# A change to a kernel

A Trainium2 kernel in raw Bass. Each change is traced through the code before it is run; then its result is given, and at the end why.

## The inputs

The reference program's inputs, by name, type and shape:

~~~text
dense_ctx: float32 [1024, 16]
ids: int32 [1024, 39]
tbl_0: float32 [1250, 16]
tbl_1: float32 [12500, 16]
tbl_2: float32 [125000, 16]
tbl_3: float32 [1000, 16]
tbl_4: float32 [125000, 16]
tbl_5: float32 [1250, 16]
tbl_6: float32 [125000, 16]
tbl_7: float32 [1250, 16]
tbl_8: float32 [125000, 16]
tbl_9: float32 [1000, 16]
tbl_10: float32 [125000, 16]
tbl_11: float32 [1250, 16]
tbl_12: float32 [125000, 16]
tbl_13: float32 [125000, 16]
tbl_14: float32 [1250, 16]
tbl_15: float32 [1250, 16]
tbl_16: float32 [125000, 16]
tbl_17: float32 [1000, 16]
tbl_18: float32 [125000, 16]
tbl_19: float32 [1000, 16]
tbl_20: float32 [12500, 16]
tbl_21: float32 [1000, 16]
tbl_22: float32 [1000, 16]
tbl_23: float32 [125000, 16]
tbl_24: float32 [1250, 16]
tbl_25: float32 [125000, 16]
tbl_26: float32 [125000, 16]
tbl_27: float32 [12500, 16]
tbl_28: float32 [1250, 16]
tbl_29: float32 [1000, 16]
tbl_30: float32 [1250, 16]
tbl_31: float32 [125000, 16]
tbl_32: float32 [125000, 16]
tbl_33: float32 [1250, 16]
tbl_34: float32 [1250, 16]
tbl_35: float32 [1000, 16]
tbl_36: float32 [12500, 16]
tbl_37: float32 [12500, 16]
tbl_38: float32 [1250, 16]
W_top1: float32 [208, 512]
b_top1: float32 [512]
W_top2: float32 [512, 256]
b_top2: float32 [256]
W_top3: float32 [256, 1]
L0_rec_W0: float32 [1521, 128]
L0_rec_W1: float32 [2496, 128]
~~~

## The kernel

This version passes the check below. Lines that stand in the diff are not repeated here, as marked.

~~~python
from contextlib import ExitStack
import numpy as np
import concourse.bass as bass
from concourse import mybir
ALU = mybir.AluOpType
ACT = mybir.ActivationFunctionType
AX = mybir.AxisListType
F32 = mybir.dt.float32
F32R = mybir.dt.float32r
BF16 = mybir.dt.bfloat16
I32 = mybir.dt.int32
P = 128
BATCH, FIELDS, DIM, MAPS = 1024, 39, 16, 128
NEXT = MAPS // 2
DENSE, TOP1, TOP2 = 16, 512, 256
BLOCKS = BATCH // P
QUARTERS = 4
TILES = BLOCKS * QUARTERS
DT = DIM // QUARTERS
BANK = 512
COLS = DT * P
PAIR = 2
WIDE = PAIR * COLS
SHIFTS = FIELDS // 2 + 1
REP = 3
ROWS0 = REP * FIELDS
CH0 = -(-SHIFTS // REP)
CH1 = -(-FIELDS // 2)
PARTS = 3
# ... lines 30 to 65 stand in the diff
    for s in range(SHIFTS):
        for f in range(FIELDS):
            g = (f + s) % FIELDS
            a[s % REP * FIELDS + f, s // REP] = f * FIELDS + g
            if s:
                b[s % REP * FIELDS + f, s // REP] = g * FIELDS + f
    return a, b
def selections():
    sel = np.zeros((PARTS, FIELDS, SELS, P), np.float32)
    for s in range(SHIFTS):
        for f in range(FIELDS):
            for g in (f, (f + s) % FIELDS):
                sel[:, g, s // REP, s % REP * FIELDS + f] = 1
    for f in range(FIELDS):
        sel[:, f, CH0 + f // 2, f % 2 * NEXT:f % 2 * NEXT + NEXT] = 1
    return sel.reshape(PARTS * FIELDS, SELS, P)
def own_squares():
    fold = np.zeros((ROWS0, CH0, FIELDS), np.float32)
    for s in range(SHIFTS):
        for f in range(FIELDS):
            for g in {f, (f + s) % FIELDS}:
                fold[s % REP * FIELDS + f, s // REP, g] = -1 if s else 2
    return fold
def build(nc, ids, tables, sel_in, fold_in, w0a_in, w0b_in, w1_in, dense_in, top1_in, b1_in, top2_in, b2_in,
          top3_in, eye_in, out):
# ... lines 91 to 124 stand in the diff
        def sem(name):
# ... lines 126 to 131 stand in the diff
        hid = sb("hid", [P, RING, COLS])
        maps = sb("maps", [P, 2, QUARTERS, COLS])
        squares = sb("squares", [P, NSQ, WIDE])
        products = sb("products", [P, NKEPT, WIDE])
        zh = sb("zh", [P, NBUF, WIDE], F32R)
        zl = sb("zl", [P, NBUF, WIDE], F32R)
        wh = sb("wh", [P, SELS, MAPS], F32R)
        wl = sb("wl", [P, SELS, MAPS], F32R)
# ... lines 140 to 160 stand in the diff
        ids_loaded = sem("ids_loaded")
        w_loaded = sem("w_loaded")
        sel_loaded = sem("sel_loaded")
        top_loaded = sem("top_loaded")
# ... lines 165 to 170 stand in the diff
        filled = sem("filled")
        copied = sem("copied")
        squared = sem("squared")
        multiplied = sem("multiplied")
        rounded = sem("rounded")
        low_v = sem("low_v")
        low_p = sem("low_p")
        summed = sem("summed")
        hid_ready = sem("hid_ready")
        direct_ready = sem("direct_ready")
# ... lines 181 to 229 stand in the diff
        def _(pool):
            def gather(f):
                pool.indirect_dma_start(rows[:, f * DIM:(f + 1) * DIM], None, tables[f],
                                        bass.IndirectOffsetOnAxis(ap=ids_now[:, f:f + 1], axis=0)).then_inc(gathered, 16)
            def gather_share(tables_, n, of):
                k = len(tables_)
                for f in tables_[k * n // of:k * (n + 1) // of]:
                    gather(f)
            def slots_of(e, i):
                if e < 0:
                    return
                b, at = place_of(e)
                start = GATHER_FIRST if e >= head else per_block - head
                if at == start and b + 2 < BLOCKS:
                    pool.wait_ge(ids_loaded, 16 * (b + 3) + i * 16)
                    pool.wait_ge(split, 4 * (b + 1) + 2 + i * 4)
                s = e - LOW_LAG
                if kind_of(s) == "0":
                    pool.wait_ge(squared, through("steps0", s, i))
# ... lines 249 to 255 stand in the diff
                if at >= start and b + 2 < BLOCKS:
                    gather_share(range(FIRST_TABLES), at - start, per_block - start)
                if at < GATHER_REST and 0 <= b < BLOCKS - 1:
                    gather_share(range(FIRST_TABLES, FIELDS), at, GATHER_REST)
            pool.wait_ge(ids_loaded, 16)
            for f in range(FIELDS):
                gather(f)
            timeline(pool, slots_of)
        @block.vector
        def _(dve):
            rows_df = rows[:].rearrange("p (f d) -> p d f", d=DIM)
            def split_rows(n, b, i):
                if n == 0:
# ... lines 269 to 274 stand in the diff
                if n == 1:
                    ins = dve.tensor_tensor(rest[:], rows_df, parts[:, :, 0, :], ALU.subtract)
                if n == 2:
                    ins = dve.tensor_copy(parts[:, :, 1, :], rest[:])
                if n == 3:
# ... lines 280 to 312 stand in the diff
                for c in range(BLOCKS):
                    if last["0", QUARTERS * c + QUARTERS - 1] + SUM_LAG == e:
                        sum_dims(0, feat_d, NEXT, c, i, direct_ready, direct_feats)
                    if last["1", QUARTERS * c + QUARTERS - 1] + SUM_LAG == e:
                        sum_dims(1, feat_c, 0, c, i, cur_ready, cur_feats)
            dve.memset(feat_d[0:NEXT, :], 0.0).then_inc(setup_v, 1)
            w0h = wh[0:ROWS0, 0:CH0, :].rearrange("p c m -> p (c m)")
            w0l = wl[0:ROWS0, 0:CH0, :].rearrange("p c m -> p (c m)")
            w1h = wh[:, CH0:SELS, :].rearrange("p c m -> p (c m)")
            w1l = wl[:, CH0:SELS, :].rearrange("p c m -> p (c m)")
            dve.wait_ge(w_loaded, 64)
            dve.tensor_tensor(stage_w0a, stage_w0a, stage_w0b, ALU.add).then_inc(setup_v, 1)
# ... lines 325 to 332 stand in the diff
            dve.tensor_copy(w0h, stage_w0a)
            dve.tensor_copy(w1h, stage_w1).then_inc(setup_v, 1)
            dve.wait_ge(setup_v, 5)
            dve.tensor_tensor(w0l, stage_w0a, w0h.bitcast(F32), ALU.subtract)
            dve.tensor_tensor(w1l, stage_w1, w1h.bitcast(F32), ALU.subtract).then_inc(w_ready, 1)
# ... lines 338 to 368 stand in the diff
                act.wait_ge(summed, through("steps", last["0", tile], i))
                act.activation(hid[0:NEXT, tile % RING, :], a[0:NEXT], ACT.Relu)
                act.activation(hid[NEXT:P, tile % RING, :], a[0:NEXT], ACT.Relu).then_inc(hid_ready, 1)
                if tile >= QUARTERS and tile % QUARTERS == 0:
                    act.wait_ge(direct_feats, tile // QUARTERS + i)
                act.activation(maps[NEXT:P, 0, tile % QUARTERS, :], a[NEXT:P], ACT.Relu).then_inc(direct_ready, 1)
            def relu1(tile, i):
                act.wait_ge(summed, through("steps", last["1", tile], i))
# ... lines 377 to 385 stand in the diff
                    copy_out(e, i)
                for tile in range(TILES):
                    if last["0", tile] + RELU_LAG == e:
                        relu0(tile, i)
# ... lines 390 to 434 stand in the diff
            def product(e, i, low):
# ... lines 436 to 448 stand in the diff
                    ins.then_inc(summed, 1)
                    return
                if c == 0 and kind == "0" and tile == 2:
# ... lines 452 to 458 stand in the diff
                else:
                    pe.wait_ge(rounded, through("steps1", e, i))
                for n in chunks:
                    for w_ in (wh, wl):
# ... lines 463 to 473 stand in the diff
                ins = pe.matmul(acc[0][0:FIELDS, 0:MAPS], fold[:, c, :], stage_w0a[:, c * MAPS:(c + 1) * MAPS],
                                start=(c == 0), stop=(c == CH0 - 1))
# ... lines 476 to 504 stand in the diff
    nc = bacc.Bacc("TRN2", target_bir_lowering=False, num_devices=1)
    arrays = {}
    def given(name, a):
        a = np.ascontiguousarray(a)
        arrays[name] = a
        return nc.dram_tensor(name, a.shape, mybir.dt.from_np(a.dtype), kind="ExternalInput").ap()
    def rows_of(w, index):
        w = np.concatenate([w, np.zeros((1, w.shape[1]), w.dtype)])
        return w[index].reshape(index.shape[0], -1)
    w0 = np.asarray(inputs["L0_rec_W0"])
    w1 = np.asarray(inputs["L0_rec_W1"])
    a, b = pairs()
    w1_at = np.arange(CH1)[None, :] * P + np.arange(P)[:, None]
    w1_at[w1_at >= FIELDS * NEXT] = -1
    t1 = np.asarray(inputs["W_top1"])
    top1 = np.zeros((P, 2, TOP1), t1.dtype)
    top1[:, 0] = t1[NEXT:NEXT + MAPS]
    top1[NEXT:, 1] = t1[0:NEXT]
    top1[0:DENSE, 1] = t1[NEXT + MAPS:]
    args = [
        given("ids_dram", np.asarray(inputs["ids"]).reshape(BLOCKS, P, FIELDS)),
        [given(f"tbl_{f}_dram", np.asarray(inputs[f"tbl_{f}"])) for f in range(FIELDS)],
        given("sel_dram", selections().reshape(PARTS * FIELDS, SELS * P)),
        given("fold_dram", own_squares()),
# ... lines 529 to 535 stand in the diff
        given("b2_dram", np.asarray(inputs["b_top2"]).reshape(-1, P).T),
        given("top3_dram", np.asarray(inputs["W_top3"]).reshape(-1, P).T),
        given("eye_dram", np.eye(P, dtype=np.float32)),
        nc.dram_tensor("y_dram", (1, BATCH), F32, kind="ExternalOutput").ap(),
    ]
    build(nc, *args)
    r = run_bass_kernel_spmd(nc, [arrays], core_ids=[0])
    return r.results[0]["y_dram"].reshape(BATCH, 1)
~~~

## The check

Each version is built for the chip and then run in the instruction-level simulator with its race detector on. The run must end, and the outputs must be finite and agree with the reference within bounds. A version can fail by a data race, a semaphore race, a deadlock, NaN or inf, wrong values, a read of memory that it has not written, or a refusal by the build. The simulator fills memory that was never written with NaN and refuses most reads of bytes that still belong to an earlier tile.

## Change 1, to the kernel above

~~~diff
--- before.py
+++ after.py
@@ -30,36 +30,52 @@
 SELS = CH0 + CH1
 STEPS0 = -(-CH0 // PAIR)
 STEPS1 = CH1 // PAIR
-TILE_EVENTS = "110" * STEPS0 + "1T1"
-AHEAD = {"1": 0, "0": 2, "T": 3}
-POOL_LOW = (0,)
+BLOCK_EVENTS = ("1D0110110110DT1", "1D01101M10110DT1", "1D01N10110110DT1", "1D0110110110DT1")
+AHEAD = {"1": 0, "P": 0, "D": 0, "0": 2, "T": 3}
+LAYER1 = "1PD"
+TOWER = "MNY"
 RING = 4
 LOOK = 3
 PE_LOW_LAG = 1
 HEAD_EVENTS = [("T", 0), ("T", 1)] + [("0", 0)] * STEPS0 + [("0", 1)] * STEPS0 + [("T", 2)] + [("-", None)] * 4
+TAIL_EVENTS = [("-", None)] * 6 + [(k, BLOCKS - 1) for k in TOWER]
 SLOTS = 3
 NBUF = 7
 NSQ = 4
-NKEPT = 2
+NKEPT = 4
+STORE_LAG = 2
+LEAD = 4
 LOW_LAG = 1
 RELU_LAG = 3
 SUM_LAG = RELU_LAG + 2
-GATHER_FIRST, FIRST_TABLES = 21, 29
+GATHER_FIRST, FIRST_TABLES = 21, 30
 GATHER_REST = 13
 SPLIT_AT = 16
 def plan():
     events, done = [], {}
-    def add(kind, tile):
-        if tile is None or tile < TILES:
-            n = done.get((kind, tile), 0)
-            done[kind, tile] = n + 1
-            events.append((kind, tile, PAIR * n))
+    def add(kind, at):
+        if kind in AHEAD and at >= TILES:
+            return
+        if kind in TOWER and at < 0:
+            kind = "-"
+        layer = "1" if kind in LAYER1 else kind
+        n = done.get((layer, at), 0)
+        done[layer, at] = n + 1
+        events.append((kind, at, PAIR * n))
     for kind, tile in HEAD_EVENTS:
         add(kind, tile)
     for t in range(TILES):
-        for kind in TILE_EVENTS:
-            add(kind, t + AHEAD[kind])
+        for kind in BLOCK_EVENTS[t % QUARTERS]:
+            add(kind, t // QUARTERS - 1 if kind in TOWER else t + AHEAD[kind])
+    for kind, b in TAIL_EVENTS:
+        add(kind, b)
     return events
+def spread_steps():
+    found = set()
+    for kinds in BLOCK_EVENTS:
+        steps = [k for k in kinds if k in LAYER1]
+        found |= {n for n, k in enumerate(steps) if k == "D"}
+    return sorted(found)
 def pairs():
     a = -np.ones((ROWS0, CH0), np.int64)
     b = -np.ones((ROWS0, CH0), np.int64)
@@ -91,34 +107,40 @@
     events = plan()
     n_ev = len(events)
     head = len(HEAD_EVENTS)
-    per_tile = len(TILE_EVENTS)
-    per_block = QUARTERS * per_tile
-    tile_at = [head + per_tile * t for t in range(TILES - max(AHEAD.values()))]
+    per_block = sum(map(len, BLOCK_EVENTS))
+    block_at = [head + per_block * b for b in range(BLOCKS)]
     KR = PARTS * FIELDS
-    counted = {"fills": "T01p", "steps": "01p", "copies": "T", "steps0": "0", "steps1": "1p",
-               "kept": "p", "low_v": "1", "low_p": "0p"}
-    def by_pool(e):
-        return events[e][0] == "0" or (events[e][0] == "1" and e >= head and
-                                       (e - head) % per_tile in POOL_LOW and (e - head) // per_tile < len(tile_at))
+    SPREAD = spread_steps()
+    FIELDS_STEP = 2 * PAIR
+    NF = FIELDS_STEP * len(SPREAD)
+    counted = {"fills": "T01P" + TOWER, "slots": "T01P" + TOWER, "steps": "01PD", "copies": "T", "steps0": "0",
+               "steps1": LAYER1, "kept": "PD", "low_v": "1", "low_p": "0PD"}
     upto = {}
     for name, kinds in counted.items():
         n, upto[name] = 0, []
-        for e, (kind, _, _) in enumerate(events):
-            n += ("p" if kind == "1" and by_pool(e) else kind) in kinds
+        for kind, _, _ in events:
+            n += kind in kinds
             upto[name].append(n)
-    a_block = {name: to[tile_at[2 * QUARTERS]] - to[tile_at[QUARTERS]] for name, to in upto.items()}
+    a_block = {name: to[block_at[2]] - to[block_at[1]] for name, to in upto.items()}
+    assert not (a_block["slots"] % SLOTS or a_block["steps"] % NBUF or a_block["steps0"] % NSQ or a_block["kept"] % NKEPT)
     def through(name, e, i):
         return upto[name][e] + i * a_block[name]
     first, last = {}, {}
     for e, (kind, tile, c) in enumerate(events):
-        first.setdefault((kind, tile), e)
-        last[kind, tile] = e
+        layer = "1" if kind in LAYER1 else kind
+        first.setdefault((layer, tile), e)
+        last[layer, tile] = e
     def buf(e):
         return (upto["steps"][e] - 1) % NBUF
     def sq(e):
         return (upto["steps0"][e] - 1) % NSQ
     def kept(e):
         return (upto["kept"][e] - 1) % NKEPT
+    def slot_of(e):
+        return slot[(upto["slots"][e] - 1) % SLOTS]
+    def user_before(e, name, back):
+        n = upto[name][e] - back
+        return None if n < 1 else upto[name].index(n)
     with ExitStack() as ctx:
         def sb(name, shape, dt=F32):
             return ctx.enter_context(nc.sbuf_tensor(name, shape, dt))
@@ -126,6 +148,8 @@
             return ctx.enter_context(nc.semaphore(name))
         ids_now = sb("ids_now", [P, FIELDS], I32)
         rows = sb("rows", [P, FIELDS * DIM])
+        rows_kept = sb("rows_kept", [P, DIM, NF])
+        xrows = sb("xrows", [NF, RING, COLS])
         rest = sb("rest", [P, DIM, FIELDS])
         parts = sb("parts", [P, DIM, PARTS, FIELDS], BF16)
         xparts = sb("xparts", [KR, RING, COLS], BF16)
@@ -140,21 +164,22 @@
         sel = sb("sel", [KR, SELS, P], BF16)
         fold = sb("fold", [ROWS0, CH0, FIELDS])
         eye = sb("eye", [P, P], BF16)
-        feat_c = sb("feat_c", [P, BATCH])
-        feat_d = sb("feat_d", [P, BATCH])
+        eye_f = sb("eye_f", [P, P])
+        feat_c = sb("feat_c", [P, P])
+        feat_d = sb("feat_d", [P, P])
+        act1 = sb("act1", [P, TOP1 // P, P])
+        act2 = sb("act2", [P, TOP2 // P, P])
         top1 = sb("top1", [P, 2, TOP1])
         top2 = sb("top2", [P, TOP1 // P, TOP2])
         top3 = sb("top3", [P, TOP2 // P])
         b1 = sb("b1", [P, TOP1 // P])
         b2 = sb("b2", [P, TOP2 // P])
         y_row = sb("y_row", [1, BATCH])
-        stage_sel = sb("stage_sel", [KR, SELS * P])
+        x_dram = nc.dram_tensor("x_dram", (RING, 2, NF // 2, COLS), F32, kind="Internal").ap()
+        stage_sel = maps[:].rearrange("p a q c -> p (a q c)")[0:KR, 0:SELS * P]
         stage_w1 = squares[:].rearrange("p a c -> p (a c)")[:, 0:CH1 * MAPS]
         stage_w0a = squares[:].rearrange("p a c -> p (a c)")[0:ROWS0, CH1 * MAPS:SELS * MAPS]
-        stage_w0b = maps[:].rearrange("p a q c -> p (a q c)")[0:ROWS0, 0:CH0 * MAPS]
-        stage_eye = maps[:].rearrange("p a q c -> p (a q c)")[:, CH0 * MAPS:CH0 * MAPS + P]
-        act1 = squares[:].rearrange("p a c -> p (a c)").rearrange("p (m n) -> p m n", m=TOP1 // P)
-        act2 = maps[:].rearrange("p a q c -> p (a q c)")[:, 0:TOP2 // P * BATCH].rearrange("p (m n) -> p m n", m=TOP2 // P)
+        stage_w0b = products[:, 0, 0:CH0 * MAPS][0:ROWS0]
         psum = ctx.enter_context(nc.psum_tensor("psum", [P, 8, BANK], F32))
         slot = [psum[:, PAIR * s:PAIR * s + PAIR, :] for s in range(SLOTS)]
         acc = [psum[:, SLOTS * PAIR + s, :] for s in range(2)]
@@ -165,6 +190,9 @@
         gathered = sem("gathered")
         split = sem("split")
         setup_v = sem("setup_v")
+        spread = [sem(f"spread{n}") for n in range(NKEPT)]
+        x_stored = sem("x_stored")
+        dense_loaded = sem("dense_loaded")
         folded = sem("folded")
         w_ready = sem("w_ready")
         sel_ready = sem("sel_ready")
@@ -181,49 +209,88 @@
         cur_ready = sem("cur_ready")
         direct_feats = sem("direct_feats")
         cur_feats = sem("cur_feats")
-        top1_mm = sem("top1_mm")
         top1_act = sem("top1_act")
-        top2_mm = sem("top2_mm")
         top2_act = sem("top2_act")
-        top3_mm = sem("top3_mm")
         y_ready = sem("y_ready")
         stored = sem("stored")
         block = ctx.enter_context(nc.Block())
         loop_from, loop_to = 1, BLOCKS - 2
         def timeline(engine, slots_of):
-            for e in range(-LOOK, tile_at[QUARTERS * loop_from]):
+            for e in range(-max(LOOK, LEAD), block_at[loop_from]):
                 slots_of(e, 0)
             with engine.Fori(0, loop_to - loop_from) as i:
-                for e in range(tile_at[QUARTERS * loop_from], tile_at[QUARTERS * (loop_from + 1)]):
+                for e in range(block_at[loop_from], block_at[loop_from + 1]):
                     slots_of(e, i)
-            for e in range(tile_at[QUARTERS * loop_to], n_ev + SUM_LAG + 4):
+            for e in range(block_at[loop_to], n_ev + SUM_LAG):
                 slots_of(e, 0)
+        def wait_low(engine, e, i):
+            if events[e][0] == "1":
+                engine.wait_ge(low_v, through("low_v", e, i))
+            else:
+                engine.wait_ge(low_p, through("low_p", e, i))
+        def spreads(e):
+            return sum(events[x][0] == "D" and kept(x) == kept(e) for x in range(e + 1))
         def kind_of(e):
             return events[e][0] if 0 <= e < n_ev else None
         def place_of(e):
             return (e - head) // per_block, (e - head) % per_block
         @block.sync
         def _(sp):
-            def load_ids(b):
-                sp.dma_start(ids_now[:], ids[b]).then_inc(ids_loaded, 16)
-            load_ids(0)
+            def spread_x(e, i):
+                _, tile, c = events[e]
+                was = user_before(e, "kept", NKEPT)
+                if was is not None:
+                    wait_low(sp, was, i)
+                if isinstance(i, int):
+                    sp.wait_ge(x_stored, 32 * (tile + 1))
+                row = FIELDS_STEP * SPREAD.index(c // PAIR)
+                for half in range(2):
+                    src = x_dram[tile % RING, half, row // 2:row // 2 + PAIR, :]
+                    sp.dma_start(products[half * NEXT:half * NEXT + NEXT, kept(e), :].rearrange("p (n c) -> p n c", n=PAIR),
+                                 src.partition_broadcast(NEXT)).then_inc(spread[kept(e)], 16)
+            def store_x(e, i):
+                tile = events[e][1]
+                sp.wait_ge(copied, through("copies", e, i))
+                for half in range(2):
+                    if half and not isinstance(i, int):
+                        sp.wait_ge(x_stored, 32 * tile + i * (32 * QUARTERS))
+                    sp.dma_start(x_dram[tile % RING, half], xrows[half * (NF // 2):(half + 1) * (NF // 2), tile % RING, :]).then_inc(x_stored, 16)
+            def load_ids(b, i):
+                src = ids[b] if isinstance(i, int) else ids[bass.ds(b + i, 1)].rearrange("a p f -> (a p) f")
+                sp.dma_start(ids_now[:], src).then_inc(ids_loaded, 16)
+            def load_dense(b, i):
+                src = dense_in[b] if isinstance(i, int) else dense_in[bass.ds(b + i, 1)].rearrange("a d n -> (a d) n")
+                sp.dma_start(feat_d[0:DENSE, :], src).then_inc(dense_loaded, 16)
+            def slots_of(e, i):
+                b, at = place_of(e)
+                if kind_of(e + LEAD) == "D":
+                    spread_x(e + LEAD, i)
+                if kind_of(e - STORE_LAG) == "T":
+                    store_x(e - STORE_LAG, i)
+                if e >= head and at == GATHER_FIRST - 3 and b + 2 < BLOCKS:
+                    sp.wait_ge(gathered, (b + 2) * (16 * FIELDS) + i * (16 * FIELDS))
+                    load_ids(b + 2, i)
+                if kind_of(e - 1) == "M" and events[e - 1][1] + 1 < BLOCKS:
+                    sp.wait_ge(filled, through("fills", e - 1, i))
+                    load_dense(events[e - 1][1] + 1, i)
+            load_ids(0, 0)
             sp.dma_start(stage_w0a, w0a_in).then_inc(w_loaded, 16)
             sp.dma_start(stage_w0b, w0b_in).then_inc(w_loaded, 16)
             sp.dma_start(fold[:], fold_in).then_inc(w_loaded, 16)
             sp.dma_start(stage_w1, w1_in).then_inc(w_loaded, 16)
-            sp.dma_start(stage_sel[:], sel_in).then_inc(sel_loaded, 16)
-            sp.dma_start(stage_eye, eye_in).then_inc(sel_loaded, 16)
+            sp.dma_start(stage_sel, sel_in).then_inc(sel_loaded, 16)
+            sp.dma_start(eye_f[:], eye_in).then_inc(sel_loaded, 16)
             sp.dma_start(top1[:], top1_in).then_inc(top_loaded, 16)
             sp.dma_start(top2[:], top2_in).then_inc(top_loaded, 16)
             sp.dma_start(top3[:], top3_in).then_inc(top_loaded, 16)
             sp.dma_start(b1[:], b1_in).then_inc(top_loaded, 16)
             sp.dma_start(b2[:], b2_in).then_inc(top_loaded, 16)
             sp.wait_ge(setup_v, 1)
-            sp.dma_start(feat_d[0:DENSE, :], dense_in).then_inc(top_loaded, 16)
-            with sp.Fori(1, BLOCKS) as b:
-                sp.wait_ge(gathered, b * (16 * FIELDS))
-                sp.dma_start(ids_now[:], ids[bass.ds(b, 1)].rearrange("a p f -> (a p) f")).then_inc(ids_loaded, 16)
-            sp.wait_ge(y_ready, 2)
+            load_dense(0, 0)
+            sp.wait_ge(gathered, 16 * FIELDS)
+            load_ids(1, 0)
+            timeline(sp, slots_of)
+            sp.wait_ge(y_ready, BLOCKS)
             sp.dma_start(out, y_row[:]).then_inc(stored, 16)
             sp.wait_ge(stored, 16)
         @block.gpsimd
@@ -249,7 +316,7 @@
                     k, q, w = buf(s), sq(s), COLS * min(PAIR, CH0 - events[s][2])
                     pool.tensor_tensor(zl[0:ROWS0, k, 0:w], squares[0:ROWS0, q, 0:w],
                                        zh[0:ROWS0, k, 0:w].bitcast(F32), ALU.subtract).then_inc(low_p, 1)
-                if kind_of(s) == "1" and by_pool(s):
+                if kind_of(s) in ("P", "D"):
                     pool.wait_ge(rounded, through("steps1", s, i))
                     pool.tensor_tensor(zl[:, buf(s), :], products[:, kept(s), :], zh[:, buf(s), :].bitcast(F32),
                                        ALU.subtract).then_inc(low_p, 1)
@@ -269,6 +336,10 @@
                     dve.wait_ge(gathered, 16 * FIELDS * (b + 1) + i * (16 * FIELDS))
                     if b > 0:
                         dve.wait_ge(filled, through("fills", first["T", QUARTERS * b - 1], i))
+                    for k, step in enumerate(SPREAD):
+                        to = rows_kept[:].rearrange("p d (h n) -> p d n h", h=2)[:, :, k * PAIR:(k + 1) * PAIR, :]
+                        src = rows_df[:, :, step * FIELDS_STEP:(step + 1) * FIELDS_STEP]
+                        dve.tensor_copy(to, src.rearrange("p d (n h) -> p d n h", h=2))
                     ins = dve.tensor_copy(parts[:, :, 0, :], rows_df)
                 else:
                     dve.wait_ge(split, 4 * b + n + i * 4)
@@ -280,33 +351,37 @@
                     ins = dve.tensor_tensor(parts[:, :, 2, :], rest[:], parts[:, :, 1, :], ALU.subtract)
                 ins.then_inc(split, 1)
             def multiply(e, i):
-                _, tile, c = events[e]
+                kind, tile, c = events[e]
                 if c == 0:
                     dve.wait_ge(hid_ready, tile + 1 + i * QUARTERS)
-                dve.wait_ge(filled, through("fills", e, i))
-                s = to = slot[e % SLOTS]
-                if by_pool(e):
-                    to = products[:, kept(e), :].rearrange("p (a b) -> p a b", a=PAIR)
-                    if upto["kept"][e] > NKEPT:
-                        was = max(x for x in range(e) if upto["kept"][x] == upto["kept"][e] - NKEPT and by_pool(x)
-                                  and events[x][0] == "1")
-                        dve.wait_ge(low_p, through("low_p", was, i))
-                dve.tensor_tensor(to, s, hid[:, tile % RING:tile % RING + 1, :].to_broadcast([P, PAIR, COLS]),
+                to = products[:, kept(e), :].rearrange("p (a b) -> p a b", a=PAIR)
+                if kind == "D":
+                    src = to
+                    dve.wait_ge(spread[kept(e)], 32 * spreads(e) + i * (32 * a_block["kept"] // NKEPT))
+                else:
+                    src = slot_of(e)
+                    dve.wait_ge(filled, through("fills", e, i))
+                    if kind == "1":
+                        to = src
+                    elif user_before(e, "kept", NKEPT) is not None:
+                        wait_low(dve, user_before(e, "kept", NKEPT), i)
+                dve.tensor_tensor(to, src, hid[:, tile % RING:tile % RING + 1, :].to_broadcast([P, PAIR, COLS]),
                                   ALU.mult).then_inc(multiplied, 1)
             def low(e, i):
                 dve.wait_ge(rounded, through("steps1", e, i))
-                dve.tensor_tensor(zl[:, buf(e), :], slot[e % SLOTS].rearrange("p a b -> p (a b)"),
+                dve.tensor_tensor(zl[:, buf(e), :], slot_of(e).rearrange("p a b -> p (a b)"),
                                   zh[:, buf(e), :].bitcast(F32), ALU.subtract).then_inc(low_v, 1)
             def sum_dims(which, feat, lo, b, i, ready, feats):
                 dve.wait_ge(ready, QUARTERS * (b + 1) + i * QUARTERS)
-                to = feat[lo:P, b * P:b * P + P] if isinstance(i, int) else feat[lo:P, bass.ds(b * P + i * P, P)]
-                dve.tensor_reduce(to, maps[lo:P, which].rearrange("p q (d b) -> p b (q d)", d=DT),
+                if b > 0:
+                    dve.wait_ge(filled, through("fills", first["M", b - 1], i))
+                dve.tensor_reduce(feat[lo:P, :], maps[lo:P, which].rearrange("p q (d b) -> p b (q d)", d=DT),
                                   AX.X, ALU.add).then_inc(feats, 1)
             def slots_of(e, i):
                 b, at = place_of(e)
-                if kind_of(e) == "1":
+                if kind_of(e) in ("1", "P", "D"):
                     multiply(e, i)
-                if kind_of(e - LOW_LAG) == "1" and not by_pool(e - LOW_LAG):
+                if kind_of(e - LOW_LAG) == "1":
                     low(e - LOW_LAG, i)
                 if e >= head and b + 1 < BLOCKS and SPLIT_AT <= at < SPLIT_AT + 4:
                     split_rows(at - SPLIT_AT, b + 1, i)
@@ -325,8 +400,8 @@
             dve.wait_ge(setup_v, 2)
             dve.tensor_scalar(stage_w0a, stage_w0a, 0.5, None, ALU.mult).then_inc(setup_v, 1)
             dve.wait_ge(sel_loaded, 32)
-            dve.tensor_copy(sel[:].rearrange("p s m -> p (s m)"), stage_sel[:])
-            dve.tensor_copy(eye[:], stage_eye).then_inc(sel_ready, 1)
+            dve.tensor_copy(sel[:].rearrange("p s m -> p (s m)"), stage_sel)
+            dve.tensor_copy(eye[:], eye_f[:]).then_inc(sel_ready, 1)
             dve.wait_ge(folded, 1)
             dve.tensor_copy(stage_w0a[0:FIELDS, 0:MAPS], acc[0][0:FIELDS, 0:MAPS]).then_inc(setup_v, 1)
             dve.wait_ge(setup_v, 4)
@@ -338,31 +413,29 @@
             for n in range(4):
                 split_rows(n, 0, 0)
             timeline(dve, slots_of)
-            for n in range(2):
-                dve.wait_ge(top3_mm, n + 1)
-                dve.tensor_copy(y_row[:, n * BANK:(n + 1) * BANK], psum[0:1, 4 + n, :]).then_inc(y_ready, 1)
         @block.scalar
         def _(act):
             def copy_out(e, i):
                 act.wait_ge(filled, through("fills", e, i))
-                src = slot[e % SLOTS][0:KR, 0, :].bitcast(BF16)[:, 0:COLS]
-                act.copy(xparts[:, events[e][1] % RING, :], src).then_inc(copied, 1)
+                src = slot_of(e)[0:KR, 0, :].bitcast(BF16)[:, 0:COLS]
+                act.copy(xparts[:, events[e][1] % RING, :], src)
+                act.copy(xrows[:, events[e][1] % RING, :], slot_of(e)[0:NF, 1, :]).then_inc(copied, 1)
             def square(e, i):
                 act.wait_ge(filled, through("fills", e, i))
-                if upto["steps0"][e] > NSQ:
-                    was = max(x for x in range(e) if upto["steps0"][x] == upto["steps0"][e] - NSQ and events[x][0] == "0")
-                    act.wait_ge(low_p, through("low_p", was, i))
+                was = user_before(e, "steps0", NSQ)
+                if was is not None:
+                    wait_low(act, was, i)
                 if upto["steps"][e] > NBUF:
                     act.wait_ge(summed, through("steps", e, i) - NBUF)
                 n = min(PAIR, CH0 - events[e][2])
-                src = slot[e % SLOTS][0:ROWS0, 0:n, :].rearrange("p a b -> p (a b)")
+                src = slot_of(e)[0:ROWS0, 0:n, :].rearrange("p a b -> p (a b)")
                 act.activation(squares[0:ROWS0, sq(e), 0:n * COLS], src, ACT.Square)
                 act.activation(zh[0:ROWS0, buf(e), 0:n * COLS], src, ACT.Square).then_inc(squared, 1)
             def round_high(e, i):
                 act.wait_ge(multiplied, through("steps1", e, i))
                 if upto["steps"][e] > NBUF:
                     act.wait_ge(summed, through("steps", e, i) - NBUF)
-                src = products[:, kept(e), :] if by_pool(e) else slot[e % SLOTS].rearrange("p a b -> p (a b)")
+                src = slot_of(e).rearrange("p a b -> p (a b)") if kind_of(e) == "1" else products[:, kept(e), :]
                 act.copy(zh[:, buf(e), :], src).then_inc(rounded, 1)
             def relu0(tile, i):
                 a = acc[(tile + 1) % 2]
@@ -377,9 +450,29 @@
                 if tile >= QUARTERS and tile % QUARTERS == 0:
                     act.wait_ge(cur_feats, tile // QUARTERS + i)
                 act.activation(maps[:, 1, tile % QUARTERS, :], acc[tile % 2], ACT.Relu).then_inc(cur_ready, 1)
+            def copy_y(e, b, i):
+                to = y_row[:, b * P:(b + 1) * P] if isinstance(i, int) else y_row[:, bass.ds(b * P + i * P, P)]
+                act.copy(to, slot_of(e)[0:1, 1, 0:P]).then_inc(y_ready, 1)
+            def tower(e, i):
+                kind, b, _ = events[e]
+                act.wait_ge(filled, through("fills", e, i))
+                if kind == "M":
+                    for m in range(TOP1 // P):
+                        ins = act.activation(act1[:, m, :], slot_of(e)[:, 0, m * P:(m + 1) * P], ACT.Relu, bias=b1[:, m:m + 1])
+                    ins.then_inc(top1_act, 1)
+                    if b > 0:
+                        copy_y(e, b - 1, i)
+                if kind == "N":
+                    for m in range(TOP2 // P):
+                        ins = act.activation(act2[:, m, :], slot_of(e)[:, 0, m * P:(m + 1) * P], ACT.Relu, bias=b2[:, m:m + 1])
+                    ins.then_inc(top2_act, 1)
+                if kind == "Y":
+                    copy_y(e, b, i)
             def slots_of(e, i):
-                if kind_of(e) == "1":
+                if kind_of(e) in ("1", "P", "D"):
                     round_high(e, i)
+                if kind_of(e) in ("M", "N", "Y"):
+                    tower(e, i)
                 if kind_of(e) == "0":
                     square(e, i)
                 if kind_of(e) == "T":
@@ -390,45 +483,72 @@
                     if last["1", tile] + RELU_LAG == e:
                         relu1(tile, i)
             act.wait_ge(w_ready, 1)
+            act.wait_ge(top_loaded, 5 * 16)
             timeline(act, slots_of)
-            act.wait_ge(top_loaded, 6 * 16)
-            for n in range(2):
-                for m in range(TOP1 // P):
-                    act.wait_ge(top1_mm, n * (TOP1 // P) + m + 1)
-                    act.activation(act1[:, m, n * BANK:(n + 1) * BANK], psum[:, n * 4 + m, :], ACT.Relu,
-                                   bias=b1[:, m:m + 1]).then_inc(top1_act, 1)
-            for n in range(2):
-                for m in range(TOP2 // P):
-                    act.wait_ge(top2_mm, n * (TOP2 // P) + m + 1)
-                    act.activation(act2[:, m, n * BANK:(n + 1) * BANK], psum[:, n * 2 + m, :], ACT.Relu,
-                                   bias=b2[:, m:m + 1]).then_inc(top2_act, 1)
         @block.tensor
         def _(pe):
+            def third_layer(e, b, i):
+                pe.wait_ge(top2_act, b + 1 + i)
+                for q in range(TOP2 // P):
+                    ins = pe.matmul(slot_of(e)[0:1, 1, 0:P], top3[:, q:q + 1], act2[:, q, :],
+                                    start=(q == 0), stop=(q == TOP2 // P - 1))
+                return ins
             def fill(e, i):
                 kind, tile, c = events[e]
-                uses = [x for x in range(e % SLOTS, e, SLOTS) if events[x][0] != "-"]
-                if uses:
-                    was = uses[-1]
-                    if events[was][0] == "T":
+                was = user_before(e, "slots", SLOTS)
+                if was is not None:
+                    of, b = events[was][:2]
+                    if of == "T":
                         pe.wait_ge(copied, through("copies", was, i))
-                    elif events[was][0] == "0":
+                    elif of == "0":
                         pe.wait_ge(squared, through("steps0", was, i))
-                    elif by_pool(was):
+                    elif of == "P":
                         pe.wait_ge(multiplied, through("steps1", was, i))
+                    elif of == "M" and b == 0:
+                        pe.wait_ge(top1_act, 1)
+                    elif of == "M":
+                        pe.wait_ge(y_ready, b + i)
+                    elif of == "N":
+                        pe.wait_ge(top2_act, b + 1 + i)
                     else:
                         pe.wait_ge(low_v, through("low_v", was, i))
-                to = slot[e % SLOTS]
+                to = slot_of(e)
+                if kind == "Y":
+                    third_layer(e, tile, i).then_inc(filled, 1)
+                    return
+                if kind == "M":
+                    if tile > 0:
+                        third_layer(e, tile - 1, i)
+                    pe.wait_ge(dense_loaded, 16 * (tile + 1) + i * 16)
+                    pe.wait_ge(direct_feats, tile + 1 + i)
+                    pe.wait_ge(cur_feats, tile + 1 + i)
+                    for m in range(TOP1 // P):
+                        for q, f in enumerate((feat_c, feat_d)):
+                            ins = pe.matmul(to[:, 0, m * P:(m + 1) * P], top1[:, q, m * P:(m + 1) * P], f[:],
+                                            start=(q == 0), stop=(q == 1))
+                    ins.then_inc(filled, 1)
+                    return
+                if kind == "N":
+                    pe.wait_ge(top1_act, tile + 1 + i)
+                    for m in range(TOP2 // P):
+                        for q in range(TOP1 // P):
+                            ins = pe.matmul(to[:, 0, m * P:(m + 1) * P], top2[:, q, m * P:(m + 1) * P], act1[:, q, :],
+                                            start=(q == 0), stop=(q == TOP1 // P - 1))
+                    ins.then_inc(filled, 1)
+                    return
                 if kind == "T":
                     pe.wait_ge(split, 4 * (tile // QUARTERS) + 4 + i * 4)
                     flat = to[0:KR, 0, :].bitcast(BF16)
                     for d in range(DT):
                         src = parts[:, tile % QUARTERS * DT + d, :, :].rearrange("p r f -> p (r f)")
-                        ins = pe.transpose(flat[:, d * P:(d + 1) * P], src, eye[:])
+                        pe.transpose(flat[:, d * P:(d + 1) * P], src, eye[:])
+                    for d in range(DT):
+                        ins = pe.transpose(to[0:NF, 1, d * P:(d + 1) * P], rows_kept[:, tile % QUARTERS * DT + d, :], eye_f[:])
                     ins.then_inc(filled, 1)
                     return
                 if kind == "0" and c == 0:
                     pe.wait_ge(copied, through("copies", first["T", tile], i))
-                m, s, end = (P, CH0 + c, SELS) if kind == "1" else (ROWS0, c, CH0)
+                m, s, end = (ROWS0, c, CH0) if kind == "0" else (P, CH0 + c, SELS)
                 for n in range(min(PAIR, end - s)):
                     ins = pe.matmul(to[0:m, n, :], sel[:, s + n, 0:m], xparts[:, tile % RING, :], start=True, stop=True)
                 ins.then_inc(filled, 1)
@@ -436,13 +556,10 @@
                 kind, tile, c = events[e]
                 k = buf(e)
                 r, w, end = (ROWS0, c, CH0) if kind == "0" else (P, CH0 + c, SELS)
-                a = acc[(tile + 1 - int(kind)) % 2]
+                a = acc[(tile + 1) % 2] if kind == "0" else acc[tile % 2]
                 chunks = range(min(PAIR, end - w))
                 if low:
-                    if by_pool(e):
-                        pe.wait_ge(low_p, through("low_p", e, i))
-                    else:
-                        pe.wait_ge(low_v, through("low_v", e, i))
+                    wait_low(pe, e, i)
                     for n in chunks:
                         ins = pe.matmul(a, wh[0:r, w + n, :], zl[0:r, k, n * COLS:(n + 1) * COLS],
                                         start=False, stop=(w + n == end - 1))
@@ -452,7 +569,7 @@
                     pe.wait_ge(direct_ready, 1)
                 if c == 0 and kind == "0" and tile >= 3:
                     pe.wait_ge(cur_ready, tile - 2 + i * QUARTERS)
-                if c == 0 and kind == "1":
+                if c == 0 and kind in LAYER1:
                     pe.wait_ge(direct_ready, min(tile + 2, TILES) + i * QUARTERS)
                 if kind == "0":
                     pe.wait_ge(squared, through("steps0", e, i))
@@ -463,11 +580,11 @@
                         pe.matmul(a, w_[0:r, w + n, :], zh[0:r, k, n * COLS:(n + 1) * COLS],
                                   start=(c == 0 and n == 0 and w_ is wh), stop=False)
             def slots_of(e, i):
-                if kind_of(e) in ("0", "1"):
+                if kind_of(e) in ("0", "1", "P", "D"):
                     product(e, i, low=False)
-                if kind_of(e + LOOK) in ("T", "0", "1"):
+                if kind_of(e + LOOK) in ("T", "0", "1", "P", "M", "N", "Y"):
                     fill(e + LOOK, i)
-                if kind_of(e - PE_LOW_LAG) in ("0", "1"):
+                if kind_of(e - PE_LOW_LAG) in ("0", "1", "P", "D"):
                     product(e - PE_LOW_LAG, i, low=True)
             pe.wait_ge(setup_v, 3)
             for c in range(CH0):
@@ -476,29 +593,8 @@
             ins.then_inc(folded, 1)
             pe.wait_ge(sel_ready, 1)
             pe.wait_ge(w_ready, 1)
+            pe.wait_ge(top_loaded, 5 * 16)
             timeline(pe, slots_of)
-            pe.wait_ge(top_loaded, 6 * 16)
-            pe.wait_ge(direct_feats, BLOCKS)
-            pe.wait_ge(cur_feats, BLOCKS)
-            for n in range(2):
-                for m in range(TOP1 // P):
-                    for q, f in enumerate((feat_c, feat_d)):
-                        ins = pe.matmul(psum[:, n * 4 + m, :], top1[:, q, m * P:(m + 1) * P],
-                                        f[:, n * BANK:(n + 1) * BANK], start=(q == 0), stop=(q == 1))
-                    ins.then_inc(top1_mm, 1)
-            for n in range(2):
-                pe.wait_ge(top1_act, (n + 1) * (TOP1 // P))
-                for m in range(TOP2 // P):
-                    for q in range(TOP1 // P):
-                        ins = pe.matmul(psum[:, n * 2 + m, :], top2[:, q, m * P:(m + 1) * P],
-                                        act1[:, q, n * BANK:(n + 1) * BANK], start=(q == 0), stop=(q == TOP1 // P - 1))
-                    ins.then_inc(top2_mm, 1)
-            for n in range(2):
-                pe.wait_ge(top2_act, (n + 1) * (TOP2 // P))
-                for q in range(TOP2 // P):
-                    ins = pe.matmul(psum[0:1, 4 + n, :], top3[:, q:q + 1], act2[:, q, n * BANK:(n + 1) * BANK],
-                                    start=(q == 0), stop=(q == TOP2 // P - 1))
-                ins.then_inc(top3_mm, 1)
 def kernel(**inputs):
     import concourse.bacc as bacc
     from concourse.bass_utils import run_bass_kernel_spmd
@@ -529,7 +625,7 @@
         given("w0a_dram", rows_of(w0, a)),
         given("w0b_dram", rows_of(w0, b)),
         given("w1_dram", rows_of(w1, w1_at)),
-        given("dense_dram", np.asarray(inputs["dense_ctx"]).T),
+        given("dense_dram", np.asarray(inputs["dense_ctx"]).reshape(BLOCKS, P, DENSE).transpose(0, 2, 1)),
         given("top1_dram", top1),
         given("b1_dram", np.asarray(inputs["b_top1"]).reshape(-1, P).T),
         given("top2_dram", np.asarray(inputs["W_top2"]).reshape(-1, P, TOP2).transpose(1, 0, 2)),
~~~

### Trace

1. The hunks, in order.
 - Constants and `plan`: new event strings with "D" and tower events M, N, Y. `NKEPT` goes from 2 to 4.
 - Counters: "slots" is added, and slots rotate by `slot_of`. `user_before` is added.
 - Buffers: `rows_kept`, `xrows`, `eye_f`, `x_dram`, smaller `feat_c`/`feat_d`, own `act1`/`act2`. Staging moves onto `maps` and `products`.
 - Semaphores: `spread[0..3]`, `x_stored`, `dense_loaded`. The `top*_mm` semaphores go.
 - SP: `spread_x`, `store_x`, `load_ids` and `load_dense` on the timeline.
 - Pool: low parts for P and D.
 - DVE: `rows_kept` copies, and D multiplies in `products`.
 - ACT: an `xrows` copy, `tower`, `copy_y`.
 - PE: fp32 transposes into bank 1 of the T slot, tower matmuls, the third layer. The old tail goes.
 - Host: `dense_dram` per block.

2. The plan by hand. `CH0`=7, `CH1`=20, `STEPS0`=4, `STEPS1`=10. The four strings hold 15, 16, 16 and 15 events, so `per_block`=62, and the head has 15. Each string has ten layer-1 events with D at step numbers 1 and 8, so `SPREAD`=[1, 8] and `NF`=8. Per block there are 4 T + 16 "0" + 32 "1" + M + N = 54 slots (54 % 3 = 0), 56 steps (% 7 = 0), 16 steps0 (% 4 = 0) and 8 kept (% 4 = 0). The new assert holds.

3. Field mapping of D. Is the broadcast in the selection's order? A step covers chunks 2k and 2k+1, so fields 4k to 4k+3, and field f sits on partitions f%2*64. `rows_kept` uses "(h n)" with h the parity, and the store splits halves 0..3 and 4..7. `spread_x` takes rows 2k..2k+1 of each half, k now being the step's index in `SPREAD`, and broadcasts to 64 partitions. The order agrees.

4. Space and staging. SBUF changes per partition are +512 (`rows_kept`), +8192 (`xrows`), +512 (`eye_f`), +2048 and +1024 (`act1`, `act2`), +8192 (`products`), -13824 (`stage_sel`), -7168 (feats): net -512 bytes. `stage_sel` needs 3456 of the 4096 elements of `maps`. `stage_w0b` lies in `products` slot 0; the first `spread_x` into it follows `sp.wait_ge(copied, ...)`, and ACT starts only after `act.wait_ge(w_ready, 1)`, so DVE has read the stage.

5. T events. `to[0:NF, 1, ...]` is fp32 from fp32 `rows_kept` with `eye_f`, 512 columns of one bank. `eye_f` is covered by `sel_loaded` 32, then `sel_ready`. Rewriting `rows_kept` waits `filled` for the last T of the previous block. Legal and ordered.

6. `x_stored`. Can a wait be met by other increments? At SP slot 12, `spread_x` for tile 0 waits `32 * (tile + 1)` = 32. `store_x` has by then issued T0 and T1 (slots 2 and 3), four DMAs of 16 each. Counts from T1 can fill the 32 while half 1 of T0 is in flight. The Trainium skill's DMA page says two DMAs in flight on one semaphore allow exactly that, and that completion is not FIFO per issuing engine. The in-loop form has the same shape: half 0 is issued before `sp.wait_ge(x_stored, 32 * tile + ...)`. This is a possible fault, open to how the detector treats DMAs issued by one engine.

7. `spread[n]`. Each carries one pair of DMAs; the next pair on the same `kept` waits for `low_p` of the D four back, which follows the DVE wait. Waits of 32, 64, ... meet exact totals. Closed.

8. The tower inside the loop. `loop_from, loop_to = 1, BLOCKS - 2`, so the body is traced from block 1's events and runs five trips, for blocks 1 to 5. In `plan`, a tower event gets `t // QUARTERS - 1`; for t = 4..7 that is 0. So the M traced in the loop has tile 0 as a Python number on all five trips, and i carries the rest.

9. Which lines are decided by that number? In PE `fill`, `if tile > 0: third_layer(e, tile - 1, i)` is false when traced, so the loop holds no third layer. In ACT `tower`, `if b > 0: copy_y(e, b - 1, i)` is false too, so the loop holds no `y_ready` increment. On trip i=0 that is right, as there is no block before block 0. On trips i=1..4 the outputs of blocks 0..3 should be made here and are not.

10. Count `y_ready`. After the loop, M in block 6 has tile 5 and copies block 4: count 1. M in block 7 copies block 5: count 2. The tail M copies block 6 and Y copies block 7: at most 4. No other printed line increments it. SP waits `sp.wait_ge(y_ready, BLOCKS)`, which is 8.

11. PE stops sooner. After block 6's M, the third slot user later has `was` = M with b = 5 and i = 0, and runs `pe.wait_ge(y_ready, b + i)`, so 5. `y_ready` can be only 1. PE never fills again, `filled` stops, and ACT, DVE and SP wait behind it. Could block 4's copy arrive in time? It does, and still gives only 1. This holds on every schedule.

12. The same static number in slot reuse. In the loop `elif of == "M" and b == 0: pe.wait_ge(top1_act, 1)` carries no i. On trip 0 it is exact; on trip 1 the count is already 1, so it passes at once. M sits at offset 7 of its tile; the next slot users are offsets 8, 9 and 10, so offset 10 reuses M's slot. PE fills it at slot 7, having waited for `rounded` of offset 6, and ACT rounds offset 6 before it runs M. Nothing else orders the four ACT reads of M's bank 0 before those matmuls. From block 2 on this is an unordered PE write against an ACT read of one bank.

13. Another `b > 0` test, in `sum_dims`: the cur sum traced in the loop is c = 0 (`last["1", 3] + 5` falls in block 1), so it has no wait on M. On trip 1 the earlier block's M is already behind DVE's later `filled` waits in `multiply`, as `filled` counts PE fills in order. Closed.

14. Id and tail checks. `load_ids(b + 2)` at offset 18 waits for gathers of b+2 blocks, all issued by offset 12; the pool waits for these ids at 21. The tail M is filled at slot last+4 and waits for DVE's sum at last+5, which needs PE only up to last+1. Neither adds a cycle.

15. Weighing. Three faults stand: `x_stored` waits that other DMAs can satisfy (possible from the start), the M slot reuse from block 2 (an unordered pair that may be spaced apart in time), and the missing `y_ready` increments (certain, at block 6 and again at SP's final wait). Only the last hangs the run whatever the timing. The forecast is a hang, with the data race and the semaphore race as the alternatives if the detector speaks earlier.

Verdict before the run: it deadlocks (chance of passing: 3 in 100).

### Result

The version failed with a semaphore race.

~~~text
SemaphoreRace: SP (I-75) waits for semaphore $111 x_stored >= 32, which can be met by SP (I-69) (incremented it to 16), SP (I-70) (incremented it to 32) and also by SP (I-72) (incremented it to 48), SP (I-73) (incremented it to 64): on hardware the wait may pass after either.
~~~

## Trying a fix

Step 6 found it: I-72 and I-73 can fill `x_stored >= 32` instead of I-69 and I-70. A repair needs one count per ring tile, awaited in the loop too. Steps 9 to 12 show the next fault; here the loop is traced from a block whose M has `tile > 0`.

~~~diff
--- before.py
+++ after.py
@@ -192,5 +192,5 @@
         setup_v = sem("setup_v")
         spread = [sem(f"spread{n}") for n in range(NKEPT)]
-        x_stored = sem("x_stored")
+        x_stored = [sem(f"x_stored{n}") for n in range(RING)]
         dense_loaded = sem("dense_loaded")
         folded = sem("folded")
@@ -215,5 +215,5 @@
         stored = sem("stored")
         block = ctx.enter_context(nc.Block())
-        loop_from, loop_to = 1, BLOCKS - 2
+        loop_from, loop_to = 2, BLOCKS - 2
         def timeline(engine, slots_of):
             for e in range(-max(LOOK, LEAD), block_at[loop_from]):
@@ -242,6 +242,5 @@
                 if was is not None:
                     wait_low(sp, was, i)
-                if isinstance(i, int):
-                    sp.wait_ge(x_stored, 32 * (tile + 1))
+                sp.wait_ge(x_stored[tile % RING], 32 * (tile // RING + 1) + i * (32 * QUARTERS // RING))
                 row = FIELDS_STEP * SPREAD.index(c // PAIR)
                 for half in range(2):
@@ -253,7 +252,5 @@
                 sp.wait_ge(copied, through("copies", e, i))
                 for half in range(2):
-                    if half and not isinstance(i, int):
-                        sp.wait_ge(x_stored, 32 * tile + i * (32 * QUARTERS))
-                    sp.dma_start(x_dram[tile % RING, half], xrows[half * (NF // 2):(half + 1) * (NF // 2), tile % RING, :]).then_inc(x_stored, 16)
+                    sp.dma_start(x_dram[tile % RING, half], xrows[half * (NF // 2):(half + 1) * (NF // 2), tile % RING, :]).then_inc(x_stored[tile % RING], 16)
             def load_ids(b, i):
                 src = ids[b] if isinstance(i, int) else ids[bass.ds(b + i, 1)].rearrange("a p f -> (a p) f")
~~~

Each `x_stored[n]` gains 32 per tile, and SP issues the store of tile t+4 only after both waits for tile t, so no other DMA can fill a count. Traced from block 2, M has tile 1: four trips copy blocks 0 to 3 and `y_ready` reaches 8. The slot after M then waits for `y_ready`. The risks are three more semaphores, a longer unrolled start and faults in left-out lines; they weigh less than the closed counts. Chance of passing: 80 in 100.

The patched version passed the check.

The run confirms that the first message is gone and that the patched version passes; it was not run on a chip. The patch cures the race: a ring slot's next store comes after the waits on the last. The wait at a tile's second D repeats the first's. The start at block 2 gives up one looped block; no run tested it alone or showed the hang of steps 9 to 11 or the slot reuse of step 12. One count per ring tile was not the only possible repair: one semaphore would also do if SP waited for each tile's two stores before it issued the next tile's.

## Why change 1 failed

The rule is in the message and in the Trainium skill's DMA page: DMAs in flight on one semaphore can fill each other's count, and completion is not FIFO per issuing engine.

Before the change nothing was stored to `x_dram`. SP's setup loads were awaited at their full totals, such as `w_loaded` at 64, and each `ids_loaded` load after the first followed a wait on `gathered`.

A chip could be harmed: by the DMA page the spread could read `x_dram` before tile 0's store has landed.

The trace in hindsight. Step 6 left its finding "open to how the detector treats DMAs issued by one engine", although the rule it had just cited already says one issuing engine gives no completion order. Step 15 made the error: it ranked the wait as merely "possible" below the hang. A semaphore race is a property of the wait, and this one is reached at SP slot 12, in the prologue, whereas the hang needs block 6. That order was printed.

The second faults named in steps 8 to 12 hold on recount, but no run showed them. The tower's `b > 0` tests are settled at build time, so `y_ready` gets at most 4 of 8, and `pe.wait_ge(top1_act, 1)` carries no `i`. The patched version traces the loop from block 2, where M has tile 1. It mends both together with the race, so its pass does not show what either would have done alone.

To carry over. When DMAs share one semaphore, list at each wait the increments that it does not count. One of them is safe if it is ordered after the wait, or after the increments that the wait counts. If it is ordered after neither, it can help to fill the count before the awaited DMAs have landed, and that is a semaphore race even when one engine issues them all. Rank it by where that wait stands, ahead of a later certain hang.
